# A change to a kernel

A Trainium2 kernel in raw Bass. Each change is traced through the code before it is run; then its result is given, and at the end why.

## The inputs

From the reference program:

~~~python
kernel_name = 'mk_xattn_ffn_d2_seqx_r8_94d4c2'
~~~

The reference program's inputs, by name, type and shape:

~~~text
x: float32 [4, 256, 256]
ctx_2048: float32 [4, 256, 256]
mask_BxSxS2_ff0: float32 [4, 256, 256]
L0_ffn_w_gate_up: float32 [2048, 256]
L0_ffn_w_proj: float32 [256, 1024]
L1_xattn_wq: float32 [256, 256]
L1_xattn_bq: float32 [256]
L1_xattn_wk: float32 [256, 256]
L1_xattn_bk: float32 [256]
L1_xattn_wv: float32 [256, 256]
L1_xattn_bv: float32 [256]
L1_xattn_wo: float32 [256, 256]
L1_xattn_bo: float32 [256]
L1_ffn_ln_w: float32 [256]
L1_ffn_ff_ln_w: float32 [256]
L1_ffn_wq: float32 [256, 2048]
L1_ffn_wk: float32 [256, 512]
L1_ffn_wv: float32 [256, 512]
L1_ffn_wo: float32 [2048, 256]
L1_ffn_wg: float32 [256, 16]
L1_ffn_w1: float32 [16, 256, 256]
L1_ffn_w3: float32 [16, 256, 256]
L1_ffn_w2: float32 [16, 256, 256]
~~~

## The kernel

This version passes the check below. Parts that the changes do not touch are left out, as marked.

~~~python
import concourse.bass as bass
from concourse import mybir
from contextlib import ExitStack
F32 = mybir.dt.float32
F16 = mybir.dt.float16
BF16 = mybir.dt.bfloat16
I32 = mybir.dt.int32
U16 = mybir.dt.uint16
ALU = mybir.AluOpType
ACT = mybir.ActivationFunctionType
AX = mybir.AxisListType
P = 128
B, S, D = 4, 256, 256
TOKENS = B * S
T = TOKENS // P
KB = D // P
TB = S // P
CHUNK = 512
CHUNKS = TOKENS // CHUNK
TC = CHUNK // P
LN_EPS = 1e-5
FP8_MAX = 448.0
FP8_LEAST_NORMAL = 2.0 ** -6
FP8_ROUND = 1.5 * 2.0 ** 20
INT_ROUND = 1.5 * 2.0 ** 23
ACT_EPS, W_EPS = 1e-4, 1e-6
Q8_EPS = 1e-8
H0 = 1024
J0 = H0 // P
U0 = CHUNKS * J0
FFN_EPS = 1.1920928955078125e-07
PIECES = 3
SUMS = PIECES * 4
XH, XD = 16, 16
SLOT = 32
XG = XH * SLOT // P
XU = XG * TB
NH, NG, HD = 32, 8, 64
GH = NH // NG
AU = NG * TB
QF = NH * HD
OB = QF // P
NE = 16
TOP_K = 4
WS = 64.0
NEG = -1e30
ARENA = 32768
def build(nc, a, out):
    top = ExitStack()
    with top:
        def sb(name, shape, dt):
            return top.enter_context(nc.sbuf_tensor(name, shape, dt))
        def sem(name):
            return top.enter_context(nc.semaphore(name))
# ... lines 55 to 136 left out
        cq = c0([B, KB, S], BF16)
        w32 = c0([PIECES, 2048], F32)
        w_bf = c0([PIECES, 2048], BF16)
        w_abs = c0([PIECES, 2048], BF16)
        w_sc = c0([PIECES, 2048], BF16)
        c_scaled, c_tmp = (t.rearrange("p b k (m n) -> p (b k m) n", m=2)
                           for t in (carver(at, at + 2048)([B, KB, S], F32) for at in (20480, 22528)))
        h_hi, h_lo = ([c0([J0, CHUNK], F16), t[:, :, :].rearrange("p t d -> p (t d)").bitcast(F16)
                       .rearrange("p (j n) -> p j n", j=J0)] for t in (work, work2))
        h_sq = c0([2, CHUNK], F32)
        w_sg = c0([PIECES, 2048], BF16)
        silu0 = c0([2, CHUNK], F32)
        h0 = carver(0, 4096)([J0, CHUNK], F32)
        wq_hi = carver(14336, 16384)([KB, QF], F16)
        wq_lo = carver(16384, 18432)([KB, QF], F16)
# ... lines 152 to 155 left out
        wkv_lo = ckv([2, KB, NG * HD], F16)
        stage = carver(5120, 9216)([2, 2048], F32)
        c1 = carver(0, 4096)
        qy = c1([XG, S], F32)
# ... lines 160 to 209 left out
        ps = top.enter_context(nc.psum_tensor("ps", [P, 8, 512], F32))[:, :, :]
# ... lines 211 to 217 left out
        ctx_loaded = sem("ctx_loaded")
        w0_loaded = [sem(f"w0_loaded{i}") for i in range(PIECES)]
        xw_loaded = sem("xw_loaded")
        vec_step = sem("vec_step")
# ... lines 222 to 247 left out
        w0_signed = sem("w0_signed")
        w0_ready = sem("w0_ready")
        src_ready = sem("src_ready")
        blocks_transposed = sem("blocks_transposed")
# ... lines 252 to 268 left out
        stage_loaded = [sem(f"stage_loaded{i}") for i in range(2)]
        fw_hi_ready = sem("fw_hi_ready")
        fw_ready = sem("fw_ready")
        bq4_ready = sem("bq4_ready")
# ... lines 273 to 311 left out
        a_pt = sem("a_pt")
        a_pt2 = sem("a_pt2")
        a_o = sem("a_o")
        a_rec = sem("a_rec")
        a_o_read = sem("a_o_read")
        ot_transposed = sem("ot_transposed")
        ot_hi_ready = sem("ot_hi_ready")
        ot_ready = sem("ot_ready")
        wo_out = sem("wo_out")
        x4_added = sem("x4_added")
        logits_out = sem("logits_out")
        logits_shifted = sem("logits_shifted")
        logits_exp = sem("logits_exp")
        e_loaded = [sem(f"e_loaded{i}") for i in range(2)]
        e_hi_ready = sem("e_hi_ready")
        e_ready = sem("e_ready")
        m_hidden = sem("m_hidden")
        m_silu = sem("m_silu")
        m_act = sem("m_act")
        m_act_hi = sem("m_act_hi")
        m_split = sem("m_split")
        m_out = sem("m_out")
        m_added = sem("m_added")
        stored = sem("stored")
        block = top.enter_context(nc.Block())
        FW = 5
        FW_DMAS = [1, 1, 2, 1, 1]
        FW_AT = [4, 6, 8, 10, 12]
        def bank_like(bank, dst):
            if len(dst.shape) == 2:
                return ps[:, bank, :]
            return ps[:, bank, :].rearrange("p (k d) -> p k d", k=KB)
        def turn_bank(n):
            return (6, 7, 0, 1, 2, 3, 4, 5, 6, 7, 2, 3)[n]
        def heads_bank(bank):
            return ps_h[:, bank, :].rearrange("p (h q) -> p h q", q=P)
        def stage_parts(a, i):
            st = stage[:, i % 2, :]
            if i < 2:
                return [(st, a["wq"].rearrange("(k p) h -> k p h", p=P)[i])]
            if i == 2:
                halves = st.rearrange("p (w k h) -> p w k h", w=2, k=KB)
                return [(halves[:, j, :, :], a[n].rearrange("(k p) h -> p k h", p=P)) for j, n in enumerate(("wk", "wv"))]
            o = (i - 3) * (OB // 2)
            return [(st.rearrange("p (o d) -> p o d", d=D),
                     a["wo"].rearrange("(o p) d -> p o d", p=P)[:, o:o + OB // 2, :])]
        def stage_target(i, hi):
            if i < 2:
                return (wq_hi if hi else wq_lo)[:, i, :]
            if i == 2:
                return (wkv_hi if hi else wkv_lo).rearrange("p w k h -> p (w k h)")
            o = (i - 3) * (OB // 2)
            return (wo_hi if hi else wo_lo)[:, o:o + OB // 2, :].rearrange("p o d -> p (o d)")
        def stage_wait(eng, i):
            eng.wait_ge(stage_loaded[i % 2], 16 * sum(FW_DMAS[i % 2:i + 1:2]))
        def load_expert(sp, a, e, slot):
            for j, name in enumerate(("w1", "w3", "w2")):
                sp.dma_start(e32[slot][:, j, :].rearrange("p (k h) -> p k h", k=KB),
                             a[name].rearrange("e (k p) h -> e p k h", p=P)[e]).then_inc(e_loaded[slot], 16)
        @block.sync
        def _(sp):
# ... lines 373 to 376 left out
            for i in range(2):
                sp.dma_start(w32[:, i, :], a["w_gate_up_t"].rearrange("(k p) h -> k p h", p=P)[i])\
                    .then_inc(w0_loaded[i], 16)
            sp.dma_start(w32[:, 2, :].rearrange("p (j d) -> p j d", j=J0),
                         a["w_proj_t"].rearrange("(j p) d -> p j d", p=P)).then_inc(w0_loaded[2], 16)
            consts = [(ones_col, "ones_col"), (neg_dup, "neg_dup"), (bq, "bq"), (bk, "bk"), (ln_w, "ln_w"), (ff_ln_w, "ff_ln_w")]
# ... lines 383 to 394 left out
            for i in range(FW):
                if i == 0:
                    sp.wait_ge(w0_cast, 2 * PIECES)
                if i >= 2:
                    sp.wait_ge(fw_ready, i - 1)
# ... lines 400 to 415 left out
        CONSTS = 12 * 16
        @block.gpsimd
        def _(pool):
            steps = 0
            def link(ins):
                nonlocal steps
                steps += 1
                ins.then_inc(pool_step, 1)
                pool.wait_ge(pool_step, steps)
            link(nc.gpsimd.memset(half_neg[:, :], -0.5))
            pool.wait_ge(mats_loaded, 48)
            for dst, src in ((group_ones, group_ones32), (ident_bf, ident), (ident_h, ident), (causal, causal32)):
                nc.gpsimd.tensor_copy(dst[:, :], src[:, :]).then_inc(const_cast, 1)
            def root_layernorm(n):
                pool.wait_ge(stats_ready, n + 1)
                link(nc.gpsimd.tensor_scalar(shifted[:, :], meanvar[:, :, 1], LN_EPS, 0.0, ALU.add, ALU.add))
                nc.gpsimd.tensor_tensor(rstd[:, :], shifted[:, :], half_neg[:, :], ALU.pow)\
                    .then_inc(rstd_ready, 1)
            root_layernorm(0)
            pool.wait_ge(ctx_amax_part, 1)
            nc.gpsimd.partition_all_reduce(wamax[:, :], wamax[:, :], P, bass.bass_isa.ReduceOp.max)\
                .then_inc(ctx_amax_all, 1)
            def signed_scale(i):
                pool.wait_ge(w0_clipped, i + 1)
                nc.gpsimd.tensor_tensor(w_sg[:, i, :], w_sg[:, i, :], w_sc[:, i, :], ALU.mult).then_inc(w0_signed, 1)
            signed_scale(0)
            signed_scale(1)
            for t in range(T):
                pool.wait_ge(fp8_scaled, t + 1)
                nc.gpsimd.tensor_tensor(x[:, t, :], x[:, t, :], work[:, t, :], ALU.add).then_inc(fp8_added, 1)
            root_layernorm(1)
            pool.wait_ge(cq_rounded, 1)
            link(nc.gpsimd.tensor_scalar(c_tmp, ctx_b, WS, 1.0, ALU.mult, ALU.mult))
            pool.wait_ge(ct_hi_ready, 1)
            nc.gpsimd.tensor_tensor(ct_lo[:, :, :, :].rearrange("p b k (m n) -> p (b k m) n", m=2), c_tmp,
                                    ct_hi[:, :, :, :].rearrange("p b k (m n) -> p (b k m) n", m=2), ALU.subtract)\
                .then_inc(ct_ready, 1)
            signed_scale(2)
            for u in range(U0):
                c, j = u // J0, u % J0
                pool.wait_ge(h0_hi_ready, u + 1)
                nc.gpsimd.tensor_tensor(h_lo[c][:, j, :], h0[:, j, :], h_hi[c][:, j, :], ALU.subtract)\
                    .then_inc(h0_split, 1)
                if u == J0 + 1 or u == U0 - 1:
                    n = 0 if u < U0 - 1 else 1
                    pool.wait_ge(ms0_ready, n + 1)
                    nc.gpsimd.tensor_tensor(inv0, ms0, half_neg[:, 0:TC], ALU.pow).then_inc(inv0_ready, 1)
            root_layernorm(2)
            pool.wait_ge(const_loaded, CONSTS)
            nc.gpsimd.tensor_scalar(bq4[:, :], bq[:, :], 0.25, 1.0, ALU.mult, ALU.mult).then_inc(bq4_ready, 1)
            with pool.Fori(0, B) as b:
                pool.wait_ge(x_scores, b * XU)
                for g in range(XG):
                    pool.wait_ge(xk_y, b * XG + g + 1)
                    nc.gpsimd.tensor_tensor(kl[:, g, :], ky[:, g, :], kh[:, g, :], ALU.subtract).then_inc(xk_ready, 1)
            root_layernorm(3)
            def root_rms(n):
                pool.wait_ge(stats_ready, n)
                link(nc.gpsimd.tensor_tensor(shifted[:, :], meanvar[:, :, 0], meanvar[:, :, 0], ALU.mult))
                link(nc.gpsimd.tensor_tensor(shifted[:, :], shifted[:, :], meanvar[:, :, 1], ALU.add))
                link(nc.gpsimd.tensor_scalar(shifted[:, :], shifted[:, :], LN_EPS, 0.0, ALU.add, ALU.add))
                nc.gpsimd.tensor_tensor(rstd2[:, :], shifted[:, :], half_neg[:, :], ALU.pow)\
                    .then_inc(rstd_ready, 1)
            pool.wait_ge(rstd_ready, 4)
            link(nc.gpsimd.tensor_tensor(shifted[:, :], rstd[:, :], rstd[:, :], ALU.mult))
            link(nc.gpsimd.tensor_tensor(shifted[:, :], shifted[:, :], meanvar[:, :, 1], ALU.mult))
            link(nc.gpsimd.tensor_scalar(shifted[:, :], shifted[:, :], LN_EPS, 0.0, ALU.add, ALU.add))
            nc.gpsimd.tensor_tensor(rstd2[:, :], shifted[:, :], half_neg[:, :], ALU.pow).then_inc(rstd_ready, 1)
            with pool.Fori(0, B) as b:
                for t in range(TB):
                    for c in range(5):
                        n = t * 5 + c
                        buf = n % 2
                        pool.wait_ge(tok_hi, b * 10 + n + 1)
                        y = yb[:, buf, :].rearrange("p (h d) -> p h d", d=HD)
                        if c:
                            last = nc.gpsimd.tensor_tensor(q2[t][:, c * 8 - 8:c * 8, 1, :], y,
                                                           q2[t][:, c * 8 - 8:c * 8, 0, :], ALU.subtract)
                        else:
                            nc.gpsimd.tensor_tensor(kb2[t][:, :, 0, :], y, ka[t][:, :, 0, :], ALU.subtract)
                            last = nc.gpsimd.tensor_tensor(kb2[t][:, :, 1, :], y, ka[t][:, :, 1, :], ALU.subtract)
                        last.then_inc(tok_split, 1)
            root_rms(5)
            with pool.Fori(0, NE // 2) as i:
                for n in range(4):
                    pool.wait_ge(m_act_hi, (4 * i + n) * 2 + 2)
                    nc.gpsimd.tensor_tensor(act_lo[:, n % 2, :, :], act32[:, n % 2, :, :], act_hi[:, n % 2, :, :],
                                            ALU.subtract).then_inc(m_split, 1)
        @block.scalar
        def _(act):
            def expert_hi_now(slot):
                nc.scalar.activation(e_hi[:, slot, :, :, :].rearrange("p w k h -> p (w k h)"),
                                     e32[slot].rearrange("p w h -> p (w h)"), ACT.Copy, scale=WS)\
                    .then_inc(e_hi_ready, 1)
            for i in range(PIECES):
                act.wait_ge(w0_loaded[i], 16)
                nc.scalar.activation(w_abs[:, i, :], w32[:, i, :], ACT.Abs).then_inc(w0_cast, 1)
                nc.scalar.activation(w_bf[:, i, :], w32[:, i, :], ACT.Copy).then_inc(w0_cast, 1)
            def group_means(i):
                act.wait_ge(w0_sums, i + 1)
                nc.scalar.activation(w_sc[:, i // 4, (i % 4) * 512:(i % 4) * 512 + 512], ps[:, 4 + i % 4, :],
                                     ACT.Copy, scale=1.0 / 64).then_inc(w0_scale, 1)
            for i in range(8):
                group_means(i)
            act.wait_ge(ctx_scale_set, 1)
            for n in range(16):
                nc.scalar.activation(c_scaled[:, n, :], ctx_b[:, n, :], ACT.Copy, scale=wrecip[:, n:n + 1])\
                    .then_inc(ctx_scaled, 1)
            for i in range(8, SUMS):
                group_means(i)
            for k in range(KB):
                act.wait_ge(q_transposed, k + 1)
                nc.scalar.activation(q_t[:, k, :], ps_bf[:, k, :], ACT.Copy).then_inc(qt_ready, 1)
            nc.scalar.activation(ct_hi[:, :, :, :], ctx32, ACT.Copy, scale=WS).then_inc(ct_hi_ready, 1)
            act.wait_ge(fp8_scale_set, 1)
            for t in range(T):
                act.wait_ge(fp8_product, t + 1)
                for m in range(2):
                    nc.scalar.activation(work[:, t, m * P:(m + 1) * P], ps[:, (t % 4) * 2, m * P:(m + 1) * P],
                                         ACT.Copy, scale=fp8_scale[:, t, 0, m:m + 1]).then_inc(fp8_first, 1)
            def split_hi(m, scale):
                for c in range(CHUNKS):
                    for k in range(KB):
                        act.wait_ge(blocks_transposed, 4 * m + c * KB + k + 1)
                        nc.scalar.activation(xt_hi[:, k, c * CHUNK:(c + 1) * CHUNK], ps[:, c * KB + k, :],
                                             ACT.Identity, scale=1.0 if scale is None else scale[:, k:k + 1])\
                            .then_inc(xt_hi_ready, 1)
            split_hi(0, None)
            def h0_hi(u):
                act.wait_ge(h0_ready, u + 1)
                nc.scalar.activation(h_hi[u // J0][:, u % J0, :], h0[:, u % J0, :], ACT.Copy).then_inc(h0_hi_ready, 1)
                if u >= 2:
                    act.wait_ge(ms_out, u - 1)
                nc.scalar.activation(h_sq[:, u % 2, :], h0[:, u % J0, :], ACT.Square).then_inc(h0_squared, 1)
            for u in range(U0):
                act.wait_ge(gate_up, u + 1)
                if u >= 2:
                    act.wait_ge(h0_ready, u - 1)
                nc.scalar.activation(silu0[:, u % 2, :], ps[:, (u % 2) * 2, :], ACT.Silu).then_inc(silu0_ready, 1)
                if u:
                    h0_hi(u - 1)
                if u in FW_AT:
                    i = FW_AT.index(u)
                    act.wait_ge(w0_ready, PIECES)
                    stage_wait(act, i)
                    nc.scalar.activation(stage_target(i, True), stage[:, i % 2, :], ACT.Copy, scale=WS)\
                        .then_inc(fw_hi_ready, 1)
            h0_hi(U0 - 1)
            act.wait_ge(xw_loaded, 64)
            for i, (dst, src) in enumerate(((xwk_hi, xwk), (xwv_hi, xwv))):
                nc.scalar.activation(dst[:, :, :], src[:, :, :], ACT.Copy, scale=WS).then_inc(xw_hi_ready, 1)
            for i, dst in enumerate((xwq_hi[:, 0, :], xwq_hi[:, 1, :], xwo_hi[:, :, :])):
                act.wait_ge(x8w_transposed, i + 1)
                nc.scalar.activation(dst, bank_like(4 + i, dst), ACT.Copy, scale=WS).then_inc(xw_hi_ready, 1)
            act.wait_ge(const_loaded, CONSTS)
            nc.scalar.activation(wg_hi[:, :, :], wg[:, :, :], ACT.Copy, scale=WS).then_inc(xw_hi_ready, 1)
            split_hi(1, None)
            act.wait_ge(bq4_ready, 1)
            def cross_hi(b, dst, bank, projected, bias, scale, signal):
                for g in range(XG):
                    act.wait_ge(projected, b * XG + g // 2 * 2 + 2)
                    nc.scalar.activation(dst[:, g, :], ps[:, bank + g // 2, (g % 2) * S:(g % 2) * S + S], ACT.Identity,
                                         bias=bias[:, g:g + 1], scale=scale).then_inc(signal, 1)
            def cross_q(b):
                cross_hi(b, qh, 0, xq_proj, bq4, 0.25 / WS, xq_h)
            def cross_k(b):
                cross_hi(b, kh, 2, xk_proj, bk, 1.0 / (WS * WS), xk_h)
            def exponentials(b, i):
                n = b * XU + i
                act.wait_ge(x_max, n + 1)
                if i >= 2 or not isinstance(b, int) or b:
                    act.wait_ge(x_pt_trans, n - 1)
                for h in range(4):
                    nc.scalar.activation(xp[:, i % 2, h, :], masked[:, i % 2, h, :], ACT.Exp,
                                         bias=xnm[:, i % 4, h:h + 1]).then_inc(x_exp, 1)
            def cross_attend(b, more):
                def pt_second(u):
                    n = b * XU + u
                    act.wait_ge(x_pt_trans, n + 1)
                    if u >= 2:
                        act.wait_ge(x_o, n - 1)
                    nc.scalar.activation(xpt[:, u % 2, 1, :], ps[:, 5, :], ACT.Copy).then_inc(x_pt2, 1)
                def output(u):
                    act.wait_ge(x_o, b * XU + u + 1)
                    nc.scalar.activation(xot[:, u % TB, u // TB, :], ps[:, 6 + u % 2, 0:P], ACT.Copy)\
                        .then_inc(x_o_read, 1)
                for i in range(2, XU + 4):
# ... lines 603 to 619 left out
            with act.Fori(0, B - 1) as b:
                cross_attend(b, True)
            cross_attend(B - 1, False)
            split_hi(2, None)
            split_hi(3, ln_w)
            def token_hi(b, n):
                t, c = n // 6, n % 6
                if c == 5:
                    act.wait_ge(proj, b * 12 + n + 1)
                    nc.scalar.activation(av[:, t, :], ps[:, c, :], ACT.Copy, scale=1.0 / WS).then_inc(v_ready, 1)
                    return
                m = t * 5 + c
                act.wait_ge(roped, b * 10 + m + 1)
                y = yb[:, m % 2, :].rearrange("p (h d) -> p h d", d=HD)
                if c:
                    last = nc.scalar.activation(q2[t][:, c * 8 - 8:c * 8, 0, :], y, ACT.Copy)
                else:
                    last = nc.scalar.activation(ka[t][:, :, :, :], y.unsqueeze(2).broadcast_to([P, NG, 2, HD]), ACT.Copy)
                last.then_inc(tok_hi, 1)
            def turned_tokens(b):
                for n in (0, 3, 6, 9):
                    t, i = n // 6, n % 6
                    act.wait_ge(tok_transposed, b * 12 + n + 1)
                    dst = qt[:, i * 8 - 16:i * 8 - 8, t * P:(t + 1) * P] if i else kat[:, :, t * P:(t + 1) * P]
                    nc.scalar.activation(dst, heads_bank(turn_bank(n)), ACT.Copy).then_inc(qt_act, 1)
            def attend(b, more):
                def pt_second(u):
                    act.wait_ge(a_pt_trans, b * AU + u + 1)
                    if u >= 2:
                        act.wait_ge(a_o, b * AU + u - 1)
                    nc.scalar.activation(apt[:, u % 2, 1, :], ps[:, 5, :], ACT.Copy).then_inc(a_pt2, 1)
                for u in range(AU):
                    n = b * AU + u
                    L = (u % 2 + 1) * P
# ... lines 654 to 658 left out
                    for i in range(GH):
                        nc.scalar.activation(ap_[:, u % 2, i, 0:L], ps[:, (u % 2) * 2 + i // 2, (i % 2) * S:(i % 2) * S + L],
                                             ACT.Exp, bias=anm[:, u % 4, i:i + 1], scale=1.0 / 8,
                                             accum_out=asum[:, u % 4, i:i + 1]).then_inc(a_exp, 1)
                if more:
# ... lines 664 to 667 left out
                for n in range(8):
                    t, i = n // 4, n % 4
                    act.wait_ge(ot_transposed, b * 8 + n + 1)
                    nc.scalar.activation(ot_hi[t][:, i * 4:i * 4 + 4, :].rearrange("p o q -> p (o q)"),
                                         ps[:, 4 + n % 4, :], ACT.Copy).then_inc(ot_hi_ready, 1)
                if more:
                    for n in range(2, 12):
# ... lines 675 to 679 left out
            with act.Fori(0, B - 1) as b:
                attend(b, True)
            attend(B - 1, False)
            act.wait_ge(e_loaded[0], 48)
# ... lines 684 to 688 left out
            def expert_hi(i, slot):
                act.wait_ge(e_loaded[slot], 48 * (i + 1))
                act.wait_ge(m_out, (4 * i - 2 + 2 * slot) * TC)
                expert_hi_now(slot)
            def act_units(i, last):
                for n in range(4):
                    for h in range(2):
                        act.wait_ge(m_hidden, (4 * i + n) * 2 + h + 1)
                        nc.scalar.activation(sg[:, h, :], ps[:, 2 * h, :], ACT.Silu, scale=1.0 / WS).then_inc(m_silu, 1)
                    for h in range(2):
                        act.wait_ge(m_act, (4 * i + n) * 2 + h + 1)
                        nc.scalar.activation(act_hi[:, n % 2, h, :], act32[:, n % 2, h, :], ACT.Copy)\
                            .then_inc(m_act_hi, 1)
                    if n == 0:
# ... lines 703 to 705 left out
            def first_second_expert():
                act.wait_ge(e_loaded[1], 48)
                expert_hi_now(1)
            act_units(0, False)
            with act.Fori(1, NE // 2 - 1) as i:
                act_units(i, False)
            act_units(NE // 2 - 1, True)
        @block.vector
        def _(vec):
            steps = 0
            def link(ins):
                nonlocal steps
                steps += 1
                ins.then_inc(vec_step, 1)
                vec.wait_ge(vec_step, steps)
            def expert_lo(i, slot):
                vec.wait_ge(e_hi_ready, 2 * i + slot + 1)
                nc.vector.scalar_tensor_tensor(e_lo[:, slot, :, :, :].rearrange("p w k h -> p (w k h)"),
                                               e32[slot].rearrange("p w h -> p (w h)"), WS,
                                               e_hi[:, slot, :, :, :].rearrange("p w k h -> p (w k h)"),
                                               ALU.mult, ALU.subtract).then_inc(e_ready, 1)
            def stat(t, src):
                nc.vector.bn_stats(stats[:, t, :], src[:, t, :]).then_inc(stat_made, 1)
            def aggregate(n):
                vec.wait_ge(stat_made, (n + 1) * T)
                for t in range(T):
                    last = nc.vector.bn_aggr(meanvar[:, t, :], stats[:, t, :])
                last.then_inc(stats_ready, 1)
            def layernorm(n, signal=None, meanwhile=None):
                aggregate(n)
                if meanwhile:
                    meanwhile()
                vec.wait_ge(rstd_ready, n + 1)
                for t in range(T):
                    last = nc.vector.tensor_scalar(xn[:, t, :], x[:, t, :], meanvar[:, t, 0:1], rstd[:, t:t + 1],
                                                   ALU.subtract, ALU.mult)
                if signal is None:
                    link(last)
                else:
                    last.then_inc(signal, 1)
            def rms_scale(n):
                vec.wait_ge(rstd_ready, n + 1)
                for t in range(T):
                    last = nc.vector.tensor_scalar(work[:, t, :], xn[:, t, :], rstd2[:, t:t + 1], None, ALU.mult)
                last.then_inc(src_ready, 1)
            def q8(src, dst, rows, am, rc, d, signal):
                link(nc.vector.tensor_reduce(am[:, 0:rows], src[:, :, :], AX.X, ALU.max, apply_absolute_value=True))
                link(nc.vector.tensor_scalar(d[:, 0:rows], am[:, 0:rows], 1.0 / 127, Q8_EPS, ALU.mult, ALU.max))
                link(nc.vector.reciprocal(rc[:, 0:rows], d[:, 0:rows]))
                for r in range(rows):
                    last = nc.vector.tensor_scalar(dst[:, r, :], src[:, r, :], rc[:, r:r + 1], 127.0, ALU.mult, ALU.min)
                link(last)
                for r in range(rows):
                    last = nc.vector.tensor_scalar(dst[:, r, :], dst[:, r, :], -127.0, INT_ROUND, ALU.max, ALU.add)
                link(last)
                for r in range(rows):
                    last = nc.vector.tensor_scalar(dst[:, r, :], dst[:, r, :], INT_ROUND, d[:, r:r + 1],
                                                   ALU.subtract, ALU.mult)
                last.then_inc(signal, 1)
            def fp8_round(v, tmp, q):
                return [
                    lambda: nc.vector.tensor_scalar(tmp.bitcast(I32), v.bitcast(I32), 0x7F800000, None,
                                                    ALU.bitwise_and),
                    lambda: nc.vector.tensor_scalar(tmp, tmp, FP8_LEAST_NORMAL, FP8_ROUND, ALU.max, ALU.mult),
                    lambda: nc.vector.tensor_tensor(v, v, tmp, ALU.add),
                    lambda: nc.vector.tensor_tensor(q, v, tmp, ALU.subtract),
                ]
            def fp8_scales(am, rc, d, eps, signal=None):
                link(nc.vector.tensor_scalar(am[:, :], am[:, :], eps, None, ALU.max))
                link(nc.vector.reciprocal(rc[:, :], am[:, :]))
                nc.vector.tensor_scalar(d[:, :], am[:, :], 1.0 / FP8_MAX, None, ALU.mult)
                scaled = nc.vector.tensor_scalar(rc[:, :], rc[:, :], FP8_MAX, None, ALU.mult)
                if signal:
                    scaled.then_inc(signal, 1)
                    vec.wait_ge(signal, 1)
                else:
                    link(scaled)
            def clip_scale(i):
                vec.wait_ge(w0_scale, 4 * i + 4)
                nc.vector.tensor_scalar(w_sg[:, i, :].bitcast(U16), w_bf[:, i, :].bitcast(U16), 0x8000, 0x3F80,
                                        ALU.bitwise_and, ALU.bitwise_or)
                nc.vector.tensor_scalar(w_sc[:, i, :], w_sc[:, i, :], 1e-8, None, ALU.max).then_inc(w0_clipped, 1)
            def ternary(i):
                w, wa, sc, sg = w_bf[:, i, :], w_abs[:, i, :], w_sc[:, i, :], w_sg[:, i, :]
                vec.wait_ge(w0_clipped, i + 1)
                link(nc.vector.scalar_tensor_tensor(wa, sc, 257.0 / 512, wa, ALU.mult, ALU.is_lt))
                vec.wait_ge(w0_signed, i + 1)
                link(nc.vector.tensor_tensor(sg, sg, wa, ALU.mult))
                link(nc.vector.tensor_tensor(wa, sg, w, ALU.subtract))
                nc.vector.tensor_tensor(w, w, wa, ALU.add).then_inc(w0_ready, 1)
            def context_amax():
                vec.wait_ge(ctx_loaded, 16)
                nc.vector.tensor_reduce(wamax[:, :], ctx_b, AX.X, ALU.max, apply_absolute_value=True)\
                    .then_inc(ctx_amax_part, 1)
            vec.wait_ge(x_loaded, 16)
            for t in range(T):
                stat(t, x)
            layernorm(0, None, context_amax)
            blocks = xn[:, :, :].rearrange("p t (k n) -> p (t k) n", k=KB)
            wk_b = work[:, :, :].rearrange("p t (k n) -> p (t k) n", k=KB)
            wk2_b = work2[:, :, :].rearrange("p t (k n) -> p (t k) n", k=KB)
            q_b = q_tok.rearrange("p t (k n) -> p (t k) n", k=KB)
            link(nc.vector.tensor_reduce(amax[:, :], blocks, AX.X, ALU.max, apply_absolute_value=True))
            fp8_scales(amax, recip, dq, ACT_EPS)
            vec.wait_ge(ctx_amax_all, 1)
            fp8_scales(wamax, wrecip, wdq, W_EPS, ctx_scale_set)
            link(nc.vector.tensor_tensor(wk_b, blocks, recip[:, :].unsqueeze(2).broadcast_to([P, 16, P]), ALU.mult))
            steps_q = fp8_round(wk_b, wk2_b, q_b)
            for s in steps_q[:-1]:
                link(s())
            steps_q[-1]().then_inc(q_rounded, 1)
            clip_scale(0)
            clip_scale(1)
            vec.wait_ge(ctx_scaled, 16)
            steps_q = fp8_round(c_scaled, c_tmp, cq.rearrange("p b k (m n) -> p (b k m) n", m=2))
            for s in steps_q[:-1]:
                link(s())
            steps_q[-1]().then_inc(cq_rounded, 1)
# ... lines 824 to 828 left out
                    wdq[:, b * KB * 2:(b + 1) * KB * 2].rearrange("p (k m) -> p k m", k=KB).unsqueeze(1)
                    .broadcast_to([P, TB, KB, 2]), ALU.mult)
            last.then_inc(fp8_scale_set, 1)
            for t in range(T):
                vec.wait_ge(fp8_product, t + 1)
                vec.wait_ge(fp8_first, 2 * t + 2)
                for m in range(2):
                    xs = work[:, t, m * P:(m + 1) * P]
                    last = nc.vector.scalar_tensor_tensor(xs, ps[:, (t % 4) * 2 + 1, m * P:(m + 1) * P],
                                                          fp8_scale[:, t, 1, m:m + 1], xs, ALU.mult, ALU.add)
                last.then_inc(fp8_scaled, 1)
            for t in range(T):
                vec.wait_ge(fp8_added, t + 1)
                stat(t, x)
            def split_lo(m, scale):
                for c in range(CHUNKS):
                    for k in range(KB):
                        vec.wait_ge(xt_hi_ready, 4 * m + c * KB + k + 1)
                        cols = slice(c * CHUNK, (c + 1) * CHUNK)
                        nc.vector.scalar_tensor_tensor(
                            xt_lo[:, k, cols], ps[:, c * KB + k, :],
                            1.0 if scale is None else scale[:, k:k + 1], xt_hi[:, k, cols],
                            ALU.mult, ALU.subtract).then_inc(xt_ready, 1)
            layernorm(1, src_ready, lambda: ternary(0))
            ternary(1)
            split_lo(0, None)
            clip_scale(2)
            def add_ffn0(c):
                for m in range(2):
                    vec.wait_ge(ffn0_out, c * TC + 2 * m + 2)
                    for t in (2 * m, 2 * m + 1):
                        xs = x[:, c * TC + t, :]
                        last = nc.vector.scalar_tensor_tensor(xs, ps[:, 4 + m, (t % 2) * D:(t % 2) * D + D],
                                                              inv0[:, t:t + 1], xs, ALU.mult, ALU.add)
                last.then_inc(ffn0_added, 1)
                vec.wait_ge(ffn0_added, c + 1)
                for t in range(TC):
                    stat(c * TC + t, x)
            def mean_square(c):
                vec.wait_ge(ms_out, (c + 1) * J0)
                nc.vector.tensor_scalar(ms0, ps[:, 6 + c, 0:TC], 1.0 / H0, FFN_EPS, ALU.mult, ALU.add)\
                    .then_inc(ms0_ready, 1)
                vec.wait_ge(inv0_ready, c + 1)
            for u in range(U0):
                c, j = u // J0, u % J0
                vec.wait_ge(silu0_ready, u + 1)
                if u == 0:
                    vec.wait_ge(ct_ready, 1)
                if u >= J0:
                    vec.wait_ge(h0_split, u - J0 + 1)
                    vec.wait_ge(h0_squared, u - J0 + 1)
                nc.vector.tensor_tensor(h0[:, j, :], ps[:, (u % 2) * 2 + 1, :], silu0[:, u % 2, :], ALU.mult)\
                    .then_inc(h0_ready, 1)
                if u in FW_AT:
                    i = FW_AT.index(u)
                    vec.wait_ge(fw_hi_ready, i + 1)
                    nc.vector.scalar_tensor_tensor(stage_target(i, False), stage[:, i % 2, :], WS,
                                                   stage_target(i, True), ALU.mult, ALU.subtract).then_inc(fw_ready, 1)
                if u == 1:
                    ternary(2)
                if u == J0 + 3:
                    mean_square(0)
                    add_ffn0(0)
            vec.wait_ge(xw_loaded, 64)
            q8(x8w, x8w, XG + KB, wamax, wrecip, wdq, x8w_quantised)
            for i, (hi, lo, src) in enumerate(((xwk_hi, xwk_lo, xwk), (xwv_hi, xwv_lo, xwv))):
                vec.wait_ge(xw_hi_ready, i + 1)
                flat = "p k h -> p (k h)"
                nc.vector.scalar_tensor_tensor(lo[:, :, :].rearrange(flat), src[:, :, :].rearrange(flat), WS,
                                               hi[:, :, :].rearrange(flat), ALU.mult, ALU.subtract).then_inc(xw_ready, 1)
            nc.vector.memset(xv[:, :, :, XD:SLOT], 1.0).then_inc(x_normed, 1)
            mean_square(1)
            add_ffn0(1)
            vec.wait_ge(ffn0_added, CHUNKS)
            def small_weights_lo():
                for i, (hi, lo) in enumerate(((xwq_hi[:, 0, :], xwq_lo[:, 0, :]), (xwq_hi[:, 1, :], xwq_lo[:, 1, :]),
                                              (xwo_hi[:, :, :], xwo_lo[:, :, :]))):
                    vec.wait_ge(xw_hi_ready, 3 + i)
                    nc.vector.scalar_tensor_tensor(lo, bank_like(4 + i, lo), WS, hi, ALU.mult, ALU.subtract)\
                        .then_inc(xw_ready, 1)
                vec.wait_ge(xw_hi_ready, 6)
                nc.vector.scalar_tensor_tensor(wg_lo[:, :, :], wg[:, :, :], WS, wg_hi[:, :, :], ALU.mult, ALU.subtract)\
                    .then_inc(xw_ready, 1)
            layernorm(2, None, small_weights_lo)
            q8(xn, work, T, amax, recip, dq, src_ready)
            split_lo(1, None)
            def cross_whole(b, dst, bank, upper, bias, scale, signal):
                for g in range(XG):
                    vec.wait_ge(upper, b * XG + g // 2 * 2 + 2)
                    nc.vector.tensor_scalar(dst[:, g, :], ps[:, bank + g // 2, (g % 2) * S:(g % 2) * S + S],
                                            scale, bias[:, g:g + 1], ALU.mult, ALU.add).then_inc(signal, 1)
            def cross_q(b):
                cross_whole(b, qy, 0, xq_h, bq4, 0.25 / WS, xq_y)
                vec.wait_ge(xq_y, (b + 1) * XG)
                for g in range(XG):
                    nc.vector.scalar_tensor_tensor(qs[:, g, :], qh[:, g, :], neg_dup[:, 0:1], qy[:, g, :],
                                                   ALU.mult, ALU.add).then_inc(xq_ready, 1)
            def cross_k(b):
                cross_whole(b, ky, 2, xk_h, bk, 1.0 / (WS * WS), xk_y)
            def cross_v(b):
                vec.wait_ge(xv_proj, b * TB + TB)
                for k in range(TB):
                    nc.vector.scalar_tensor_tensor(
                        xv[:, k, :, 0:XD], ps[:, 6, k * D:(k + 1) * D].rearrange("p (h d) -> p h d", d=XD),
                        1.0 / (WS * WS), bv[:, :].rearrange("p (h d) -> p h d", d=XD), ALU.mult, ALU.add)\
                        .then_inc(xv_ready, 1)
            def mask_and_max(b, i):
# ... lines 936 to 947 left out
                vec.wait_ge(x_masked, n + 1)
                nc.vector.tensor_scalar(xnm[:, i % 4, :], xmax[:, i % 4, :], -1.0, None, ALU.mult).then_inc(x_max, 1)
            def cross_attend(b, more):
                for i in range(2, XU + 2):
# ... lines 952 to 979 left out
            with vec.Fori(0, B - 1) as b:
                cross_attend(b, True)
            cross_attend(B - 1, False)
            vec.wait_ge(x_normed, T + 1)
            q8(work, work, T, amax, recip, dq, src_ready)
            link(nc.vector.tensor_tensor(x[:, :, :], x[:, :, :], bo[:, :].unsqueeze(1).broadcast_to([P, T, D]), ALU.add))
            split_lo(2, None)
            for t in range(T):
                vec.wait_ge(xo_out, t + 1)
                nc.vector.scalar_tensor_tensor(x[:, t, :], ps[:, 4 + t % 4, 0:D], 1.0 / WS, x[:, t, :],
                                               ALU.mult, ALU.add).then_inc(xo_added, 1)
                if t:
# ... lines 992 to 1016 left out
            def score_max(b, i):
                n = b * AU + i
                L = (i % 2 + 1) * P
                sp_ = (i % 2) * 2
                vec.wait_ge(a_scores, n + 1)
                scores = ps[:, sp_:sp_ + 2, :].rearrange("p m (h l) -> p m h l", l=S)[:, :, :, 0:L]
                nc.vector.tensor_reduce(amx[:, i % 4, :].rearrange("p (m h) -> p m h", m=2), scores,
                                        AX.X, ALU.max).then_inc(a_mx, 1)
                vec.wait_ge(a_mx, n + 1)
                nc.vector.tensor_scalar(anm[:, i % 4, :], amx[:, i % 4, :], -1.0 / 8, None, ALU.mult)\
                    .then_inc(a_max, 1)
            def turned_tokens(b):
                for n in (1, 2, 4, 5, 7, 8, 10, 11):
                    if n == 10:
                        score_max(b, 0)
                    t, i = n // 6, n % 6
                    vec.wait_ge(tok_transposed, b * 12 + n + 1)
                    dst = qt[:, i * 8 - 16:i * 8 - 8, t * P:(t + 1) * P] if i > 1 else kbt[:, :, t * P:(t + 1) * P]
                    nc.vector.tensor_copy(dst, heads_bank(turn_bank(n))).then_inc(qt_vec, 1)
            def attend(b, more):
# ... lines 1037 to 1072 left out
                for t in range(TB):
                    vec.wait_ge(wo_out, b * TB + t + 1)
                    nc.vector.scalar_tensor_tensor(xn[:, b * TB + t, :], ps[:, 6 + t, 0:D], 1.0 / WS, xn[:, b * TB + t, :],
                                                   ALU.mult, ALU.add).then_inc(x4_added, 1)
                    vec.wait_ge(x4_added, b * TB + t + 1)
# ... lines 1078 to 1086 left out
            with vec.Fori(0, B - 1) as b:
                attend(b, True)
            attend(B - 1, False)
            vec.wait_ge(x4_added, T)
# ... lines 1091 to 1094 left out
            vec.wait_ge(logits_out, 1)
            link(nc.vector.tensor_scalar(logits, ps[:, 4, 0:T * NE].rearrange("p (t e) -> p t e", e=NE), 1.0 / WS, None,
                                         ALU.mult))
            rival = logits.unsqueeze(2).broadcast_to([P, T, NE, NE])
# ... lines 1099 to 1104 left out
            def ties():
                link(nc.vector.tensor_tensor(equal, equal, below[:, :, :].unsqueeze(1).broadcast_to([P, T, NE, NE]),
                                             ALU.mult))
            def gates():
                link(nc.vector.tensor_tensor(above, above, equal, ALU.add))
                link(nc.vector.tensor_reduce(rank, above, AX.X, ALU.add))
                link(nc.vector.tensor_scalar(rank, rank, TOP_K - 0.5, None, ALU.is_lt))
                vec.wait_ge(logits_exp, 1)
                link(nc.vector.tensor_tensor(expw, expw, rank, ALU.mult))
                link(nc.vector.tensor_reduce(wsum, expw, AX.X, ALU.add))
                link(nc.vector.reciprocal(wsum, wsum))
                link(nc.vector.tensor_scalar(wsum, wsum, 1.0 / WS, None, ALU.mult))
                link(nc.vector.tensor_tensor(gate[:, :, :], expw, wsum.unsqueeze(2).broadcast_to([P, T, NE]), ALU.mult))
            def add_expert(i, n):
                slot, c = n // 2, n % 2
                for t in range(TC):
                    if t % 2 == 0:
                        vec.wait_ge(m_out, (4 * i + n) * TC + t + 2)
                    xs = x[:, c * TC + t, :]
                    nc.vector.scalar_tensor_tensor(
                        xs, ps[:, 4 + (n % 2) * 2 + t // 2, (t % 2) * D:(t % 2) * D + D],
                        gate[:, c * TC + t, bass.ds(2 * i + slot, 1)], xs, ALU.mult, ALU.add).then_inc(m_added, 1)
# ... lines 1127 to 1151 left out
        def _(pe):
# ... lines 1153 to 1155 left out
            for i in range(SUMS):
# ... lines 1157 to 1160 left out
                mm(ps[:, 4 + i % 4, :], group_ones[:, :], w_abs[:, i // 4, (i % 4) * 512:(i % 4) * 512 + 512],
                   start=True, stop=True).then_inc(w0_sums, 1)
            pe.wait_ge(q_rounded, 1)
            for k in range(KB):
# ... lines 1165 to 1178 left out
            def transpose_tokens(m, src):
                pe.wait_ge(src_ready, m + 1)
                for c in range(CHUNKS):
                    for k in range(KB):
                        for t in range(TC):
                            last = nc.tensor.transpose(ps[:, c * KB + k, t * P:(t + 1) * P],
                                                       src[:, c * TC + t, k * P:(k + 1) * P], ident[:, :])
                        last.then_inc(blocks_transposed, 1)
            pe.wait_ge(fp8_scaled, T)
            transpose_tokens(0, xn)
            pe.wait_ge(w0_ready, 2)
            pe.wait_ge(xt_ready, 4)
            pe.wait_ge(const_loaded, CONSTS)
# ... lines 1192 to 1204 left out
            def sum_squares(u):
                c, j = u // J0, u % J0
                pe.wait_ge(h0_squared, u + 1)
                for t in range(TC):
                    last = mm(ps[:, 6 + c, t:t + 1], h_sq[:, u % 2, t * P:(t + 1) * P], ones_col[:, :],
                              start=(j == 0 and t == 0), stop=(j == J0 - 1 and t == TC - 1))
                last.then_inc(ms_out, 1)
            def ffn0_down(c):
                pe.wait_ge(w0_ready, PIECES)
                if c:
                    pe.wait_ge(ffn0_added, c)
                pe.wait_ge(h0_split, (c + 1) * J0)
                for t in range(TC):
                    n = 0
# ... lines 1219 to 1245 left out
            def products(dst, pairs):
                n = 0
                for (ah, al), (bh, bl) in pairs:
                    for l, r in ((ah, bh), (ah, bl), (al, bh)):
                        last = mm(dst, l, r, start=(n == 0), stop=(n == 3 * len(pairs) - 1))
                        n += 1
                return last
# ... lines 1253 to 1255 left out
            def project_q(b):
                tok = bass.ds(b * S, S)
                for g in range(XG):
                    slots = slice(g * P, (g + 1) * P)
                    products(ps[:, g // 2, (g % 2) * S:(g % 2) * S + S],
                             [((xwq_hi[:, k, slots], xwq_lo[:, k, slots]), (xt_hi[:, k, tok], xt_lo[:, k, tok]))
                              for k in range(KB)]).then_inc(xq_proj, 1)
            def project_k(b):
                for g in range(XG):
                    slots = slice(g * P, (g + 1) * P)
                    products(ps[:, 2 + g // 2, (g % 2) * S:(g % 2) * S + S],
                             [((xwk_hi[:, k, slots], xwk_lo[:, k, slots]), (ct_hi[:, b, k, :], ct_lo[:, b, k, :]))
                              for k in range(KB)]).then_inc(xk_proj, 1)
            def project_v(b):
                for t in range(TB):
                    rows = slice(t * P, (t + 1) * P)
                    products(ps[:, 6, t * D:(t + 1) * D],
                             [((ct_hi[:, b, k, rows], ct_lo[:, b, k, rows]), (xwv_hi[:, k, :], xwv_lo[:, k, :]))
                              for k in range(KB)]).then_inc(xv_proj, 1)
# ... lines 1275 to 1374 left out
            def a_score(b, u):
                n, g, t = b * AU + u, u // TB, u % TB
                L = (t + 1) * P
                if u >= 2:
                    pe.wait_ge(a_exp, GH * (n - 1))
                for h in range(GH):
                    q = qt[:, g * GH + h, t * P:(t + 1) * P]
                    bank, at = (u % 2) * 2 + h // 2, (h % 2) * S
                    mm(ps[:, bank, at:at + L], q, kat[:, g, 0:L], start=True, stop=False)
                    mm(ps[:, bank, at + t * P:at + L], ident_bf[:, :], causal[:, :], start=False, stop=False)
                    last = mm(ps[:, bank, at:at + L], q, kbt[:, g, 0:L], start=False, stop=True)
                last.then_inc(a_scores, 1)
# ... lines 1387 to 1410 left out
                def a_turn(u):
                    n, t = b * AU + u, u % TB
                    pe.wait_ge(a_exp, GH * n + GH)
                    if u:
                        pe.wait_ge(a_pt, n)
                    if t and u > 1:
                        pe.wait_ge(a_pt2, b * (AU // 2) + u // 2)
                    for k in range(t + 1):
                        for h in range(GH):
                            last = nc.tensor.transpose(ps[:, 4 + k, h * P:(h + 1) * P],
                                                       ap_[:, u % 2, h, k * P:(k + 1) * P], ident[:, :])
                    last.then_inc(a_pt_trans, 1)
                def a_values(u):
                    n, g, t = b * AU + u, u // TB, u % TB
                    pe.wait_ge(a_pt, n + 1)
                    if t:
                        pe.wait_ge(a_pt2, (n + 1) // 2 if isinstance(b, int) else b * (AU // 2) + u // 2 + 1)
                    if u >= 2:
                        pe.wait_ge(a_o_read, n - 1)
                    for h in range(GH):
                        for k in range(t + 1):
                            last = mm(ps[:, 6 + u % 2, h * HD:(h + 1) * HD], apt[:, u % 2, k, h * P:(h + 1) * P],
                                      av[:, k, g * HD:(g + 1) * HD], start=(k == 0), stop=(k == t))
                    last.then_inc(a_o, 1)
# ... lines 1435 to 1498 left out
            def down(i, n, first):
                slot, unit = n // 2, 4 * i + n
                pe.wait_ge(m_split, unit + 1)
                if not first or n >= 2:
                    pe.wait_ge(m_added, (unit - 1) * TC)
                for t in range(TC):
                    rows = slice(t * P, (t + 1) * P)
                    products(ps[:, 4 + (n % 2) * 2 + t // 2, (t % 2) * D:(t % 2) * D + D],
                             [((act_hi[:, n % 2, k, rows], act_lo[:, n % 2, k, rows]),
                               (e_hi[:, slot, 2, k, :], e_lo[:, slot, 2, k, :])) for k in range(KB)]).then_inc(m_out, 1)
            def pe_units(i, first):
                for n in range(4):
                    hidden(i, n, first)
                    if n:
                        down(i, n - 1, first)
                    elif not first:
                        down(i - 1, 3, False)
# ... lines 1516 to 1557 left out
def kernel(**inputs):
# ... lines 1559 to 1564 left out
    aps = {n: nc.dram_tensor(n + "_dram", v.shape, _mybir.dt.from_np(v.dtype), kind="ExternalInput").ap()
           for n, v in arrays.items()}
    out = nc.dram_tensor("out_dram", (TOKENS, D), F32, kind="ExternalOutput").ap()
# ... lines 1568 to 1571 left out
~~~

## The check

Each version is built for the chip and then run in the instruction-level simulator with its race detector on. The run must end, and the outputs must be finite and agree with the reference within bounds. A version can fail by a data race, a semaphore race, a deadlock, NaN or inf, wrong values, a read of memory that it has not written, or a refusal by the build. The simulator fills memory that was never written with NaN and refuses most reads of bytes that still belong to an earlier tile.

## Change 1, to the kernel above

~~~diff
--- before.py
+++ after.py
@@ -336,7 +336,7 @@
         block = top.enter_context(nc.Block())
         FW = 5
         FW_DMAS = [1, 1, 2, 1, 1]
-        FW_AT = [4, 6, 8, 10, 12]
+        FW_AT = [5, 8, 11, 13, 15]
         def bank_like(bank, dst):
             if len(dst.shape) == 2:
                 return ps[:, bank, :]
@@ -456,6 +456,12 @@
                 pool.wait_ge(h0_hi_ready, u + 1)
                 nc.gpsimd.tensor_tensor(h_lo[c][:, j, :], h0[:, j, :], h_hi[c][:, j, :], ALU.subtract)\
                     .then_inc(h0_split, 1)
+                if u in FW_AT:
+                    i = FW_AT.index(u)
+                    pool.wait_ge(w0_ready, PIECES)
+                    stage_wait(pool, i)
+                    nc.gpsimd.tensor_scalar(stage_target(i, True), stage[:, i % 2, :], WS, 1.0, ALU.mult, ALU.mult)\
+                        .then_inc(fw_hi_ready, 1)
                 if u == J0 + 1 or u == U0 - 1:
                     n = 0 if u < U0 - 1 else 1
                     pool.wait_ge(ms0_ready, n + 1)
@@ -554,12 +560,6 @@
                 nc.scalar.activation(silu0[:, u % 2, :], ps[:, (u % 2) * 2, :], ACT.Silu).then_inc(silu0_ready, 1)
                 if u:
                     h0_hi(u - 1)
-                if u in FW_AT:
-                    i = FW_AT.index(u)
-                    act.wait_ge(w0_ready, PIECES)
-                    stage_wait(act, i)
-                    nc.scalar.activation(stage_target(i, True), stage[:, i % 2, :], ACT.Copy, scale=WS)\
-                        .then_inc(fw_hi_ready, 1)
             h0_hi(U0 - 1)
             act.wait_ge(xw_loaded, 64)
             for i, (dst, src) in enumerate(((xwk_hi, xwk), (xwv_hi, xwv))):
@@ -785,14 +785,20 @@
                 nc.vector.tensor_scalar(w_sg[:, i, :].bitcast(U16), w_bf[:, i, :].bitcast(U16), 0x8000, 0x3F80,
                                         ALU.bitwise_and, ALU.bitwise_or)
                 nc.vector.tensor_scalar(w_sc[:, i, :], w_sc[:, i, :], 1e-8, None, ALU.max).then_inc(w0_clipped, 1)
-            def ternary(i):
+            def ternary_steps(i):
                 w, wa, sc, sg = w_bf[:, i, :], w_abs[:, i, :], w_sc[:, i, :], w_sg[:, i, :]
                 vec.wait_ge(w0_clipped, i + 1)
                 link(nc.vector.scalar_tensor_tensor(wa, sc, 257.0 / 512, wa, ALU.mult, ALU.is_lt))
+                yield
                 vec.wait_ge(w0_signed, i + 1)
                 link(nc.vector.tensor_tensor(sg, sg, wa, ALU.mult))
+                yield
                 link(nc.vector.tensor_tensor(wa, sg, w, ALU.subtract))
+                yield
                 nc.vector.tensor_tensor(w, w, wa, ALU.add).then_inc(w0_ready, 1)
+            def ternary(i):
+                for _ in ternary_steps(i):
+                    pass
             def context_amax():
                 vec.wait_ge(ctx_loaded, 16)
                 nc.vector.tensor_reduce(wamax[:, :], ctx_b, AX.X, ALU.max, apply_absolute_value=True)\
@@ -853,6 +859,7 @@
             ternary(1)
             split_lo(0, None)
             clip_scale(2)
+            projection_steps = ternary_steps(2)
             def add_ffn0(c):
                 for m in range(2):
                     vec.wait_ge(ffn0_out, c * TC + 2 * m + 2)
@@ -879,16 +886,16 @@
                     vec.wait_ge(h0_squared, u - J0 + 1)
                 nc.vector.tensor_tensor(h0[:, j, :], ps[:, (u % 2) * 2 + 1, :], silu0[:, u % 2, :], ALU.mult)\
                     .then_inc(h0_ready, 1)
+                if u == J0 + 3:
+                    mean_square(0)
+                    add_ffn0(0)
                 if u in FW_AT:
                     i = FW_AT.index(u)
                     vec.wait_ge(fw_hi_ready, i + 1)
                     nc.vector.scalar_tensor_tensor(stage_target(i, False), stage[:, i % 2, :], WS,
                                                    stage_target(i, True), ALU.mult, ALU.subtract).then_inc(fw_ready, 1)
-                if u == 1:
-                    ternary(2)
-                if u == J0 + 3:
-                    mean_square(0)
-                    add_ffn0(0)
+                if u < 4:
+                    next(projection_steps, None)
             vec.wait_ge(xw_loaded, 64)
             q8(x8w, x8w, XG + KB, wamax, wrecip, wdq, x8w_quantised)
             for i, (hi, lo, src) in enumerate(((xwk_hi, xwk_lo, xwk), (xwv_hi, xwv_lo, xwv))):
~~~

### Trace

1. The diff, in order.
- `FW_AT` becomes `[5, 8, 11, 13, 15]`.
- The gpsimd `u` loop gains, after `h0_split`, waits on `w0_ready` and `stage_loaded`, and a `tensor_scalar` from `stage` to the hi target that increments `fw_hi_ready`.
- The scalar engine loses the same block.
- `ternary` becomes a generator, `ternary_steps`, with three yields and a wrapper.
- `projection_steps = ternary_steps(2)` is created after `clip_scale(2)`.
- The vector `u` loop runs `mean_square(0)`/`add_ffn0(0)` before the FW block, and takes one projection step at each `u < 4`.

2. Constants. `J0 = 8`, `CHUNKS = 2`, so `U0 = 16`. `FW_AT` has five entries, all below 16, so pieces i = 0..4 are each made once on gpsimd and once on vector. `J0 + 3 = 11` now falls on FW piece 2, and `J0 + 1 = 9` and `U0 - 1 = 15` are the gpsimd root points. Piece 4 falls on 15.

3. Does the generator emit all of ternary 2? At u=0, `next` runs the `w0_clipped` wait and the compare, then yields. At u=1 it runs the `w0_signed` wait for 3 and the multiply. At u=2 it runs the subtract. At u=3 it runs the add with `.then_inc(w0_ready, 1)`, after which the generator ends and the default `None` absorbs it. Each `link` counts `steps` when it is called, so the `vec_step` targets follow emission order. Pieces 0 and 1 go through the wrapper, which exhausts the generator. `w0_ready` reaches 3 after u=3, and every link is waited on before the next step reads its result.

4. Can those steps stall? `signed_scale(2)` stands on gpsimd before its `u` loop and needs `w0_clipped` 3, which `clip_scale(2)` gives before the vector loop. It also follows `ct_ready`, which needs scalar's `ct_hi_ready` from earlier. Nothing in it needs a later `h0`, so this part closes.

5. Does vector at u=5 wait on something that needs vector itself? Vector has issued `h0_ready` 6, then waits `fw_hi_ready` 1. Gpsimd at u=5 needs `h0_hi_ready` 6. Scalar issues `h0_hi(5)` after the Silu of unit 6, which needs `gate_up` 7 and `h0_ready` 5. `h0_hi(5)` itself needs `h0_ready` 6 and `ms_out` 4, that is `sum_squares(3)`. Unit 6 uses banks 0 and 1, last read by vector at unit 4, already passed. The body of `gate_and_up` is left out; the printed dependencies contain no later vector instruction. `w0_ready` 3 was given at u=3. `stage_loaded[0]` needs 16 x 1; SP waits only `w0_cast` 6 for it among the printed lines.

6. Middle trip, u=8. Vector waits `h0_split` 1 and `h0_squared` 1, writes, then waits `fw_hi_ready` 2. Gpsimd at u=8 is before its u=9 root wait, so piece 1 is not stuck behind `ms0_ready`. `stage_loaded[1]` needs `FW_DMAS[1]`, 16. No cycle.

7. The suspicious trip, u=11. Gpsimd stops at u=9 in `pool.wait_ge(ms0_ready, 1)`. Vector must issue `mean_square(0)` before waiting for piece 2, made by gpsimd at u=11. The hunk puts `mean_square(0)` and `add_ffn0(0)` first. Vector at u=9, 10, 11 needs `h0_split` 2, 3, 4, while gpsimd has given 10 before stopping. Vector then gives `ms0_ready` 1 after `ms_out` 8; gpsimd writes `inv0` and gives `inv0_ready`; vector proceeds. `add_ffn0(0)` needs `ffn0_out`, and `ffn0_down(0)` needs `w0_ready` 3 and `h0_split` 8, both met. Part of that body is left out. Vector then waits `fw_hi_ready` 3: gpsimd passes u=10 and u=11 with `h0_hi(11)`, which needs Silu 12 and h0 unit 10, all available. The swapped order is what closes the loop.

8. Stage slots. Piece 2 needs 16 x (1+2) = 48 on slot 0, loaded after `fw_ready` 1 (vector u=5). Piece 3 needs 16 x 2 = 32 on slot 1, after `fw_ready` 2 (u=8). Piece 4 needs 16 x 4 = 64 on slot 0, after `fw_ready` 3 (u=11). All are given before the vector wait that depends on them. May SP overwrite `stage` while gpsimd still reads? `fw_ready` comes from a vector instruction that waited for gpsimd's `fw_hi_ready`, so both readers are finished. The Trainium skill's DMA page says only the full 16 per DMA means the data landed; these sums ask for full counts, and a slot's next load is held behind `fw_ready`.

9. Last trip, u=15. Scalar leaves its loop and issues `h0_hi(15)`, needing `h0_ready` 16 and `ms_out` 14. Gpsimd subtracts, gives `h0_split` 16, makes piece 4, then waits `ms0_ready` 2. Vector receives `fw_hi_ready` 5, finishes the loop and later calls `mean_square(1)`. Since piece 4 precedes that root wait in gpsimd's code, no cycle forms. `ffn0_down(1)` needs `ffn0_added` 1, from u=11, and `h0_split` 16.

10. Do the new gpsimd writes hit live bytes? `wq_hi` is words 14336 to 16384. Its former tenants appear to be the weight arrays; the start of `c0` is left out. The old scalar block guarded this with `w0_ready` at `PIECES`, and the new one has the same wait. `w0_ready` has only vector as its printed producer, and its third increment follows the last reads of `w_abs`, `w_sc` and `w_sg`. Gpsimd's own read of `w_sc` was waited on by vector through `w0_signed`. The `wo` placement is left out; its write now comes later than before, behind the same waits.

11. Removing the block from scalar also removed scalar's waits on `w0_ready` and `stage_loaded`. Does a later scalar write lose its order? Vector passes `fw_hi_ready` 1 at u=5, which is after gpsimd saw `w0_ready` 3; its `h0_ready` increments from u=6 carry that on, and scalar waits up to `h0_ready` 16 in `h0_hi(15)`. The ordering on ternary work is therefore kept. `xw_hi` writes also stand behind `xw_loaded`; its placement is left out.

12. Neighbours and legality on gpsimd. The new instruction reads fp32 SBUF and writes fp16 SBUF, not PSUM. The same two-multiply form already writes `c_tmp` and `bq4`. The instructions before and after it use `h0`, `h_hi`, `h_lo`, `ms0`, `half_neg`, `inv0`, none of them its operands, so the skill's warning that consecutive Pool instructions do not order the cores has nothing to bite on. Vector reads the result only after `fw_hi_ready`.

13. Values. The hi part is `stage * 64` rounded to fp16, and vector computes `stage * 64 - hi` from that same stored hi. The pair keeps its sum whatever the rounding of hi. `fw_hi_ready` now comes from gpsimd alone, in order.

14. Weighing. Nothing found fails. The riskiest place is vector's wait for piece 2 at u=11 against gpsimd's root wait at u=9, closed by `mean_square(0)` standing before the `fw_hi_ready` wait. The riskiest new access is gpsimd's write to `wq_hi`, closed by `pool.wait_ge(w0_ready, PIECES)`. The remaining risk is in left-out tensor-engine order. The forecast is a pass.

Verdict before the run: it passes the check (chance of passing: 87 in 100).

### Result

The version passed the check.

## Why change 1 passed

A near version deadlocked:

~~~text
DeadlockException: Deadlock detected!
simulate(): machine quiescent with 47 timeline(s) still parked — deadlock:
  core 0 I-1682: parked on SemWait { wait: SyncWait { sync_type: semaphore, id: 159, ant_name: Some("fw_hi_ready"), wait_mode: sem_ge_imm, wait_value: Some(3), wait_reg: None }, receive_overhead_ns: 7 }
  core 0 I-214: parked on SemWait { wait: SyncWait { sync_type: semaphore, id: 150, ant_name: Some("ms0_ready"), wait_mode: sem_ge_imm, wait_value: Some(1), wait_reg: None }, receive_overhead_ns: 35 }
[cut]
~~~

From that version to this one:

~~~diff
--- before.py
+++ after.py
@@ -887,4 +887,7 @@
                 nc.vector.tensor_tensor(h0[:, j, :], ps[:, (u % 2) * 2 + 1, :], silu0[:, u % 2, :], ALU.mult)\
                     .then_inc(h0_ready, 1)
+                if u == J0 + 3:
+                    mean_square(0)
+                    add_ffn0(0)
                 if u in FW_AT:
                     i = FW_AT.index(u)
@@ -894,7 +897,4 @@
                 if u < 4:
                     next(projection_steps, None)
-                if u == J0 + 3:
-                    mean_square(0)
-                    add_ffn0(0)
             vec.wait_ge(xw_loaded, 64)
             q8(x8w, x8w, XG + KB, wamax, wrecip, wdq, x8w_quantised)
~~~

Vector, gpsimd and the FW split now depend on each other inside the `u` loop. At u=9, which is `J0 + 1`, gpsimd stops at `pool.wait_ge(ms0_ready, n + 1)` with value 1. Only vector's `mean_square(0)`, issued at u=11, supplies it. Piece 2 also falls on u=11, since `FW_AT` is `[5, 8, 11, 13, 15]`, and gpsimd can make it only after that root wait.

The order inside vector's u=11 trip therefore decides the case: `mean_square(0)` must stand before `vec.wait_ge(fw_hi_ready, i + 1)`. In the near version it stood after. The message shows I-1682 parked on `fw_hi_ready` 3 and I-214 on `ms0_ready` 1, which are exactly these two waits; their engines follow from the code. In the passing version vector gives `ms0_ready` first, gpsimd writes `inv0` and goes on to u=11, and `fw_hi_ready` 3 arrives.

In the kernel before the change scalar produced `fw_hi_ready`, so gpsimd's root wait did not hold the piece back, and piece 2 came at u=8.

The last trip is safe too: piece 4 precedes gpsimd's wait for `ms0_ready` 2, and vector calls `mean_square(1)` only after its loop. The rule comes from the code: a wait must not precede, on its own engine, the increment its producer needs. The cycle needs no special timing, so a chip would likely hang on the near version (not run).

The trace in hindsight. The forecast was right. Step 7 decided it: it set gpsimd's u=9 stop against vector's u=11 wait and found the swapped order to be what breaks the cycle. No step's conclusion is false, but two are loose. In step 5 vector read only bank 1 at unit 4, and scalar's Silu read bank 0. In step 7 `h0_hi(11)` itself waits for `h0_ready` 12, that is unit 11, which vector has given by then; unit 10 is what Silu 12 waits for. The recount agrees: `h0_split` 2, 3, 4 are needed against 10 given, and stage waits are 48, 32 and 64. Steps 5 and 7 leaned on the left-out `gate_and_up` and the partly left-out `ffn0_down`; step 10 on the left-out start of `c0` and the `wo` placement. The pass settles those doubts for the simulator only: the run ended and no race was reported.

To carry over. When a producer moves to another engine's in-order queue, list the waits ahead of it on that queue, and check that the consumer issues the increments for those waits before it waits for the product, above all in trips where both fall on the same index.
